# A change to a kernel

A Trainium2 kernel in raw Bass. Each change is traced through the code before it is run; then its result is given, and at the end why.

## The inputs

From the reference program:

~~~python
kernel_name = 'mk_xattn_ffn_d1_seqx_r4_282c24'
~~~

The reference program's inputs, by name, type and shape:

~~~text
x: float32 [32, 256, 256]
ctx_1024: float32 [32, 120, 256]
L0_xattn_Wq: float32 [256, 256]
L0_xattn_Wk: float32 [256, 256]
L0_xattn_Wv: float32 [256, 256]
L0_xattn_Wp: float32 [256, 256]
L0_xattn_bp: float32 [256]
L0_ffn_norm_weight: float32 [256]
L0_ffn_router_weight: float32 [16, 256]
L0_ffn_router_bias: float32 [16]
L0_ffn_fc1_weight: float32 [16, 1024, 256]
L0_ffn_fc1_bias: float32 [16, 1024]
L0_ffn_fc2_weight: float32 [16, 256, 1024]
L0_ffn_fc2_bias: float32 [16, 256]
~~~

## The kernel

This version passes the check below. Parts that the changes do not touch are left out, as marked.

~~~python
import concourse.bass as bass
from concourse import mybir
from contextlib import ExitStack
FP32 = mybir.dt.float32
FP32R = mybir.dt.float32r
BF16 = mybir.dt.bfloat16
FP16 = mybir.dt.float16
I32 = mybir.dt.int32
U32 = mybir.dt.uint32
ALU = mybir.AluOpType
ACT = mybir.ActivationFunctionType
AX = mybir.AxisListType
P = 128
B, S, D = 32, 256, 256
M = 120
H, DH = 16, 16
KD = D // P
TB = S // P
N = B * S
NT = N // P
E = 16
F = 1024
KF = F // P
CAP = N // E
NC = 8
CT = N // NC
TC = NT // NC
GT = CAP // P
EG = 4
SA, SB = 32, 16
EPS = 1e-5
SCALE = DH ** -0.5
HP = P // 2
HN, HALVES, HE = 4, 2, 2
MAX_ROW = 3
NQ = TB * HN
# ... lines 37 to 42 stand in the diff
    def pair(name, shape, dt):
        return [sb(f"{name}{u}", shape, dt) for u in range(2)]
    wq_sb, wk_sb, wv_sb, wp_sb = (sb(n, [P, KD, D], FP32) for n in ("wq_sb", "wk_sb", "wv_sb", "wp_sb"))
    bp_sb = sb("bp_sb", [P, D], FP32)
    nw_sb = sb("nw_sb", [P, KD], FP32)
    rw_sb = sb("rw_sb", [P, KD, E], FP32)
    rb_sb = sb("rb_sb", [P, E], FP32)
    minus_half = sb("minus_half", [P, TB], FP32)
    warm = sb("warm", [P, 1], FP32)
    no_max = sb("no_max", [H, S], FP32)
    ones = sb("ones", [HALVES, H * M], FP32)
    X = pair("X", [P, TB, D], FP32)
    XB = pair("XB", [P, TB, D], FP32)
    CTX = pair("CTX", [P, KD, M], FP32)
# ... lines 57 to 64 left out
    VA = pair("VA", [P, H, DH, 2], FP32)
    NM = pair("NM", [P, TB, H], FP32)
    NMT = sb("NMT", [H, S], FP32R)
    PT = pair("PT", [P, H, S], FP32)
# ... lines 69 to 112 left out
    pool_passed, dve_passed, sp_passed = sem("pool_passed"), sem("dve_passed"), sem("sp_passed")
    def wait(eng, s, value):
        if not isinstance(value, int) or value > 0:
            eng.wait_ge(s, value)
    def known(b):
        return isinstance(b, int)
# ... lines 119 to 121 left out
    def run(eng, step, first, last):
        lo = last + 2 + (last + 2) % 2
        hi = (B + first) // 2 * 2
        for s in range(first, lo):
            step(s // 2, s % 2)
        with eng.Fori(lo // 2, hi // 2) as i:
# ... lines 128 to 133 left out
    def _(sp):
# ... lines 135 to 155 left out
        def hold(s, value):
            wait(sp, s, value)
            if not known(value):
                sp.sem_inc(sp_passed, 1)
        def step(i, c):
# ... lines 161 to 218 left out
            def store_xn2():
                b, u, j, live = batch(i, c, 4)
                if live:
                    hold(xn2_ready, b + 1)
                    sp.dma_start(xn_table.rearrange("(p t) d -> p t d", t=NT)[:, bass.ds(TB * b, TB), :],
# ... lines 224 to 243 left out
    def _(pool):
# ... lines 245 to 254 left out
        def step(i, c):
            def deviations(off, mv, ve, rstd, scale, add, stats_ready, ve_ready, rstd_ready):
                b, u, j, live = batch(i, c, off)
                if live:
                    pool.wait_ge(stats_ready, b + 1)
                    pool.sem_inc(pool_passed, 1)
# ... lines 261 to 263 left out
            def normalise(src, mv, rstd, dst, ready):
                pool.sem_inc(pool_passed, 1)
                for t in range(TB):
                    ins = pool.tensor_scalar(dst[:, t, :], src[:, t, :], mv[:, t, 0:1], rstd[:, t:t + 1],
                                             ALU.subtract, ALU.mult)
# ... lines 269 to 307 left out
    def _(act):
        act.wait_ge(pool_const, NCONST)
        act.activation(warm[:, :], minus_half[:, 0:1], ACT.Exp)
        def step(i, c):
# ... lines 312 to 318 left out
            def keep_pv(half, ready):
                b, u, j, live = batch(i, c, 0)
                if live:
                    act.wait_ge(pv_done, HN * b + 2 * (half + 1))
                    wait(act, oc_moved, 16 * b)
                    wait(act, rc_moved, 16 * b)
                    act.activation(PVS[:, half, :], pv_bank[half][:, :], ACT.Copy).then_inc(ready, 1)
            def rows():
                b, u, j, live = batch(i, c, -2)
                if live:
                    act.wait_ge(xnT_done, b + 1)
                    wait(act, q_done, b - 1)
                    act.activation(XNT[u][:, :, :], xn_bank[:, :], ACT.Copy).then_inc(xnT_ready, 1)
            def maxima():
                b, u, j, live = batch(i, c, -1)
                if live:
# ... lines 335 to 338 left out
                    act.activation(NMT[:, :], max_bank[0:H, 0:S], ACT.Copy).then_inc(nmT_ready, 1)
            def queries():
                b, u, j, live = batch(i, c, -2)
                if live:
# ... lines 343 to 346 left out
                    act.activation(QH[:, :, :], query_bank[:, :], ACT.Copy).then_inc(qh_ready, 1)
            def values():
                b, u, j, live = batch(i, c, -1)
                if live:
                    act.wait_ge(v_done, b + 1)
                    wait(act, pv_done, HN * (b - 1))
                    act.activation(VA[u][0:M, :, :, 0], value_bank[0:M, 0:D], ACT.Copy).then_inc(va_ready, 1)
            def keys():
                b, u, j, live = batch(i, c, -2)
                if live:
# ... lines 357 to 362 left out
                    for f in range(HALVES):
                        ins = act.activation(KH[HP * f:HP * (f + 1), f, :, :], key_bank[HP * f:HP * (f + 1), 0:HE * M], ACT.Copy)
                    ins.then_inc(kh_ready, 1)
            def rows2():
                b, u, j, live = batch(i, c, 3)
                if live:
# ... lines 369 to 372 left out
                    for k in range(KD):
                        ins = act.activation(XN2T[u][:, k, :], xn2_bank[:, k * S:(k + 1) * S], ACT.Copy, scale=nw_sb[:, k:k + 1])
# ... lines 375 to 393 left out
    def _(dve):
# ... lines 395 to 399 left out
        def step(i, c):
            def statistics(src, bn, mv, t0, stats_a, ready):
                for t in range(TB):
                    dve.bn_stats(bn[:, t, :], src[:, t, :]).then_inc(stats_a, 1)
                dve.wait_ge(stats_a, t0)
                dve.sem_inc(dve_passed, 1)
# ... lines 406 to 415 left out
            def low_queries():
                b, u, j, live = batch(i, c, -2)
                if live:
# ... lines 419 to 422 left out
                    dve.tensor_tensor(QL[:, :, :], query_bank[:, :].rearrange("p (e q) -> p e q", q=S),
                                      QH[:, :, :].bitcast(FP32), ALU.subtract).then_inc(ql_ready, 1)
# ... lines 425 to 437 left out
            def low_keys():
                b, u, j, live = batch(i, c, -3)
                if live:
# ... lines 441 to 444 left out
                    for f in range(HALVES):
                        own = slice(HP * f, HP * (f + 1))
                        ins = dve.tensor_tensor(KL[own, f, :, :], key_bank[own, 0:HE * M].rearrange("p (e m) -> p e m", m=M),
                                                KH[own, f, :, :].bitcast(FP32), ALU.subtract)
# ... lines 449 to 483 left out
    def _(pe):
        pe.wait_ge(pool_const, 2)
        pe.wait_ge(wk_loaded, 16)
        def step(i, c):
            def transpose_rows(dst, src, done):
                for k in range(KD):
                    for t in range(TB):
                        ins = pe.transpose(dst[:, k * S + t * P:k * S + (t + 1) * P], src[:, t, k * P:(k + 1) * P],
# ... lines 492 to 559 left out
            def maxima():
                b, u, j, live = batch(i, c, -1)
                if live:
# ... lines 563 to 567 left out
                    for t in range(TB):
                        ins = pe.transpose(max_bank[0:H, t * P:(t + 1) * P], NM[u][:, t, :], ident[:, :])
                    ins.then_inc(nmT_done, 1)
            def scores(n, off):
                b, u, j, live = batch(i, c, off)
                if live:
                    if n == 0:
                        pe.wait_ge(max_moved[u], 16 * (j + 1))
                    wait(pe, exp_ready, H // HE * b + 2 * n)
                    for e in range(HE):
                        for f in range(HALVES):
                            own = slice(HP * f, HP * (f + 1))
# ... lines 580 to 582 left out
            def weigh(k, off):
                b, u, j, live = batch(i, c, off)
                if live:
# ... lines 586 to 596 left out
                    pe.wait_ge(exp_ready, H // HE * b + 2 * (k + 1))
# ... lines 598 to 664 left out
def search_constants(pool, consts, same_e, same_e_below, same_e16, zero_row):
# ... lines 666 to 668 left out
    for k in range(-(NC - 1), NC):
# ... lines 670 to 677 left out
def sum_experts(eng, tree, src, ready):
    for k, dst in enumerate(tree):
# ... lines 680 to 682 left out
        eng.tensor_tensor(dst[:, :, :], src[:, :, 0:w], src[:, :, w:2 * w], ALU.add).then_inc(ready, 1)
        src = dst
def search_phase(nc, ctx, sem, bank, ident, L, probs, front, slot_table, first_ranks, w1T, b1, w2T, nw, same_e, same_e_below, same_e16, zero_row):
# ... lines 686 to 688 left out
    LP = sb("LP", [P, TC, NC * E], FP32)
# ... lines 690 to 692 left out
    prefix, chosen = front["prefix"], front["chosen"]
# ... lines 694 to 699 left out
    tree = [sb(f"tree{k}", [P, NT, E >> (k + 1)], FP32) for k in range(4)]
    expl = sb("expl", [P, NT, E], FP32)
    mx, rsm = sb("mx", [P, NT, 1], FP32), sb("rsm", [P, NT, 1], FP32)
    logits_t = bank[0:2]
    cnt_bank = bank[2]
    lp_ready, lt_done = sem("lp_ready"), sem("lt_done")
    step_dve, bit_ready = sem("step_dve"), sem("bit_ready")
    count_ready, total_done = sem("count_ready"), sem("total_done")
    mx_ready, lx_ready, ex_ready = sem("mx_ready"), sem("lx_ready"), sem("ex_ready")
    sum_ready, rsm_ready, probs_ready = sem("sum_ready"), sem("rsm_ready"), sem("probs_ready")
    prefix_ready = sem("prefix_ready")
    block = ctx.enter_context(nc.Block())
    @block.sync
    def _(sp):
        sp.dma_start(front["W1"][:, :, :], w1T[0:1, :, :].rearrange("o (k p) f -> p (o k) f", p=P)) \
            .then_inc(front["w1_loaded"], 16)
        sp.dma_start(front["W2"][:, :, :], w2T[0:1, :, :].rearrange("o (k p) d -> p (o k) d", p=P)) \
# ... lines 717 to 729 stand in the diff
        pool.tensor_tensor(expl[:, :, :], L[:, :, :], mx[:, :, :].to_broadcast([P, NT, E]), ALU.subtract) \
# ... lines 731 to 740 stand in the diff
    @block.scalar
# ... lines 742 to 750 stand in the diff
        def then(ins):
            n[0] += 1
            ins.then_inc(step_dve, 1)
            dve.wait_ge(step_dve, n[0])
        dve.tensor_copy(LP[:, :, :].rearrange("p j (c e) -> p j c e", e=E),
                        L[:, :, :].rearrange("p (c j) e -> p j c e", j=TC)).then_inc(lp_ready, 1)
        dve.tensor_reduce(mx[:, :, 0], L[:, :, :], axis=AX.X, op=ALU.max).then_inc(mx_ready, 1)
        dve.wait_ge(lt_done, 1)
        for j in range(2):
            ins = dve.tensor_copy(LT[:, 512 * j:512 * (j + 1)], logits_t[j][:, :])
        then(ins)
        dve.tensor_scalar(junk[:, :], LT[:, :], 0.0, None, ALU.is_ge, ALU.add, accum_out=count16[:, :]) \
            .then_inc(count_ready, 1)
        dve.memset(bit[0][:, :], 1 << 30).then_inc(bit_ready, 1)
# ... lines 765 to 786 left out
        with dve.Fori(0, 31 // ROUNDS) as turn:
# ... lines 788 to 799 left out
        dve.sem_inc(count_ready, 1)
# ... lines 801 to 805 left out
        then(dve.tensor_tensor_scan(prefix[:, :], eq[:, :], zero_row[:, :], need[:, 3:4], ALU.add, ALU.add))
        then(dve.scalar_tensor_tensor(eq[:, :], prefix[:, :], need[:, 4:5], eq[:, :], ALU.is_le, ALU.mult))
        then(dve.tensor_tensor(chosen[:, :], gt[:, :], eq[:, :], ALU.add))
        dve.tensor_tensor_scan(prefix[:, :], chosen[:, :], zero_row[:, :], need[:, 6:7], ALU.add, ALU.add) \
            .then_inc(prefix_ready, 1)
    @block.tensor
    def _(pe):
# ... lines 813 to 822 left out
        with pe.Fori(1, 32 // ROUNDS) as turn:
# ... lines 824 to 828 left out
def front_tensors(nc, ctx, sem):
    def sb(name, shape, dt):
        return ctx.enter_context(nc.sbuf_tensor(name, shape, dt))
    return {
        "W1": sb("W1", [P, KD, F], FP32), "W2": sb("W2", [P, KF, D], FP32),
        "W1H": sb("W1H", [P, KD, F], FP32R), "W1L": sb("W1L", [P, KD, F], FP32R),
        "W2H": sb("W2H", [P, KF, D], FP32R), "W2L": sb("W2L", [P, KF, D], FP32R),
        "B1": sb("B1", [P, E * KF], FP32), "NW": sb("NW", [P, KD], FP32),
        "w1_loaded": sem("w1_loaded"), "w2_loaded": sem("w2_loaded"), "c_loaded": sem("c_loaded"),
        "w1h_ready": sem("w1h_ready"), "w1l_ready": sem("w1l_ready"),
        "w2h_ready": sem("w2h_ready"), "w2l_ready": sem("w2l_ready"),
        "prefix": sb("prefix", [P, CT], FP32), "chosen": sb("chosen", [P, CT], FP32),
        "first_stored": sem("first_stored"), "ranks_stored": sem("ranks_stored"),
    }
def expert_phase(nc, ctx, sem, bank, ident, probs, front, slot_table, first_ranks, first_gates, xn_table, w1T, w2T, b2, out):
# ... lines 844 to 847 left out
    W1, W2, W1H, W1L, W2H, W2L, B1, NW = (front[n] for n in ("W1", "W2", "W1H", "W1L", "W2H", "W2L", "B1", "NW"))
    prefix, chosen, first_stored, ranks_stored = (front[n] for n in ("prefix", "chosen", "first_stored", "ranks_stored"))
    XG = pair("XG", [P, GT, D], FP32)
    p_row = sb("p_row", [P, P], FP32)
    s_col = sb("s_col", [P, GT], FP32)
    first_row = sb("first_row", [P, 1, E], FP32)
    ones16 = sb("ones16", [P, P], FP16)
    spread = sb("spread", [P, E, NC, TC], FP16)
    ends = sb("ends", [P, E, NT], FP16)
    below = sb("below", [P, GT, EG, NT], FP16)
    tile_of = sb("tile_of", [P, E, GT], FP32)
    row_f, row_of = sb("row_f", [P, E, GT], FP32), sb("row_of", [P, E + 2, GT], I32)
    RK, RI = pair("RK", [P, GT, 2 * P], FP32), pair("RI", [P, GT], I32)
    FR, first_place = pair("FR", [P, GT, P], FP32), pair("first_place", [P, GT], FP32)
    before, picked = pair("before", [P, GT, P], FP16), pair("picked", [P, GT, P], FP32)
    place = pair("place", [P, GT], FP32)
    G = pair("G", [P, GT], FP32)
    all_gates = sb("all_gates", [P, E, GT], FP32)
    out_row = sb("out_row", [P, E, GT], I32)
    gate_total, no_gate, gate_sum, gate_scale = (sb(n, [P, NT, 1], FP32) for n in
                                                 ("gate_total", "no_gate", "gate_sum", "gate_scale"))
    B2 = pair("B2", [P, D], FP32)
    II, IO = pair("II", [P, GT], I32), pair("IO", [P, GT], I32)
    GK = pair("GK", [P, GT], FP32)
    XTH, XTL = pair("XTH", [P, KD, CAP], FP32R), pair("XTL", [P, KD, CAP], FP32R)
    HF = [sb(f"HF{n}", [P, CAP], FP32) for n in range(4)]
    HH, HL = pair("HH", [P, KF, CAP], FP32R), pair("HL", [P, KF, CAP], FP32R)
    Y0 = sb("Y0", [P, GT, D], FP32)
    C = pair("C", [P, GT, D], FP32)
# ... lines 877 to 879 left out
    xt_bank = bank[0:2]
    h_bank = bank[2:6]
    y_bank = bank[6:8]
    ends_bank, taken_bank, gates_bank = bank[2:4], bank[6:8], bank[6:8]
    b2_loaded = [sem(f"b2_loaded{u}") for u in range(2)]
    w1_loaded, w2_loaded, c_loaded = front["w1_loaded"], front["w2_loaded"], front["c_loaded"]
    w1h_ready, w1l_ready, w2h_ready, w2l_ready = (front[n] for n in ("w1h_ready", "w1l_ready", "w2h_ready", "w2l_ready"))
    gathered = [sem(f"gathered{u}") for u in range(2)]
    first_ranked = [sem(f"first_ranked{u}") for u in range(2)]
    first_gated = [sem(f"first_gated{u}") for u in range(2)]
    ranked = [sem(f"ranked{u}") for u in range(2)]
    rank_consts, spread_ready, ends_done, ends_ready = (sem(n) for n in ("rank_consts", "spread_ready", "ends_done", "ends_ready"))
    below_ready, tile_ready, row_ready = sem("below_ready"), sem("tile_ready"), sem("row_ready")
    ri_ready, place_ready, idx_ready = sem("ri_ready"), sem("place_ready"), sem("idx_ready")
# ... lines 894 to 900 stand in the diff
    added, gk_ready = sem("added"), sem("gk_ready")
    y_half, c_half = sem("y_half"), sem("c_half")
    pool_passed, dve_passed = sem("pool_passed_e"), sem("dve_passed_e")
    block = ctx.enter_context(nc.Block())
# ... lines 905 to 911 stand in the diff
            sp.wait_ge(w2l_ready, e)
            sp.dma_start(W2[:, :, :], w2T[bass.ds(e, 1), :, :].rearrange("o (k p) d -> p (o k) d", p=P)) \
                .then_inc(w2_loaded, 16)
        def load_b(e, u, first=False):
# ... lines 916 to 928 stand in the diff
                         gates_t[E * c:E * (c + 1), :, :]).then_inc(gates_stored, 16)
        with sp.Fori(1, E // 2) as i:
            for u in range(2):
                load_1(2 * i + u)
                load_2(2 * i + u)
                load_b(2 * i + u, u)
    @block.gpsimd
    def _(pool):
        def lookup(dst, table, rows, done):
            for g in range(GT):
                pool.indirect_dma_start(out=dst[:, g, :], out_offset=None, in_=table,
                                        in_offset=bass.IndirectOffsetOnAxis(ap=rows[:, g:g + 1], axis=0)).then_inc(done, 16)
        def ranks(i, u):
            e = 2 * i + u
            pool.wait_ge(ri_ready, e - 1)
            pool.sem_inc(pool_passed, 1)
            lookup(RK[u], slot_table, RI[u], ranked[u])
        def gather(i, u):
            e = 2 * i + u
            pool.wait_ge(idx_ready, e + 1)
            pool.wait_ge(xt_done, e - 1)
            pool.sem_inc(pool_passed, 1)
            lookup(XG[u], xn_table, II[u], gathered[u])
        def add_up(i, u, first):
            e = 2 * i + u
            pool.wait_ge(c_ready, e + 1)
            if not first:
                pool.wait_ge(added, 16 * GT * e)
            pool.sem_inc(pool_passed, 1)
            for g in range(GT):
                pool.indirect_dma_start(out=out, in_=C[u][:, g, :], in_offset=None, compute_op=ALU.add,
                                        out_offset=bass.IndirectOffsetOnAxis(ap=IO[u][:, g:g + 1], axis=0)) \
                    .then_inc(added, 16)
        pool.iota(s_col[:, :], pattern=[[1, GT]], base=0, channel_multiplier=GT,
                  allow_small_or_imprecise_dtypes=True).then_inc(rank_consts, 1)
        pool.iota(first_row[:, :, :], pattern=[[0, 1], [NT, E]], base=0, channel_multiplier=0,
                  allow_small_or_imprecise_dtypes=True).then_inc(rank_consts, 1)
        pool.iota(p_row[:, :], pattern=[[1, P]], base=0, channel_multiplier=0,
                  allow_small_or_imprecise_dtypes=True).then_inc(rank_consts, 1)
        pool.memset(row_of[:, E:E + 2, :], 0).then_inc(rank_consts, 1)
        pool.wait_ge(first_stored, 32)
        pool.wait_ge(row_ready, 1)
        for u in range(2):
            lookup(FR[u], first_ranks, row_of[:, u, :], first_ranked[u])
# ... lines 973 to 993 stand in the diff
        add_up(E // 2 - 1, 0, False)
        for half, ready, count in ((0, c_half, 1), (1, c_ready, E)):
            pool.wait_ge(ready, count)
            if half == 0:
                pool.wait_ge(added, 16 * GT * (E - 1))
            pool.sem_inc(pool_passed, 1)
            for g in range(2 * half, 2 * half + 2):
                pool.indirect_dma_start(out=out, in_=C[1][:, g, :], in_offset=None, compute_op=ALU.add,
                                        out_offset=bass.IndirectOffsetOnAxis(ap=IO[1][:, g:g + 1], axis=0)) \
                    .then_inc(added, 16)
        pool.wait_ge(added, 16 * GT * E)
    @block.vector
    def _(dve):
        def ends_of(g):
            es = slice(EG * g, EG * (g + 1))
            dve.tensor_copy(ends[:, es, :], ends_bank[g // 2][:, g % 2 * EG * NT:(g % 2 + 1) * EG * NT]
                            .rearrange("p (e t) -> p e t", t=NT)).then_inc(ends_ready, 1)
        def tiles(g):
            es = slice(EG * g, EG * (g + 1))
            dve.wait_ge(ends_ready, g + 1)
            for r in range(GT):
# ... lines 1015 to 1020 left out
            dve.tensor_tensor(row_f[:, es, :], tile_of[:, es, :],
                              first_row[:, :, es].rearrange("p o e -> p e o").to_broadcast([P, EG, GT]), ALU.add) \
                .then_inc(tile_ready, 1)
            dve.wait_ge(tile_ready, 2 * g + 2)
            dve.tensor_copy(row_of[:, es, :], row_f[:, es, :]).then_inc(row_ready, 1)
        def gate_values():
# ... lines 1027 to 1039 left out
            dve.reciprocal(gate_scale[:, :, :], gate_sum[:, :, :]).then_inc(gate_step, 1)
            dve.wait_ge(gate_step, 5)
            dve.tensor_tensor(gates[:, :, :].rearrange("p j (c e) -> p c j e", e=E), probs[:, :, :].rearrange("p (c j) e -> p c j e", j=TC),
                              gate_scale[:, :, :].rearrange("p (c j) o -> p c j o", j=TC).to_broadcast([P, NC, TC, E]),
                              ALU.mult).then_inc(gates_ready, 1)
        def keep_gate_rows():
            dve.wait_ge(gates_t_done, 1)
            for k in range(2):
                ins = dve.tensor_copy(gates_t[:, TC // 2 * k:TC // 2 * (k + 1), :],
                                      gates_bank[k][:, :].rearrange("p (j q) -> p j q", q=P))
            ins.then_inc(gates_t_ready, 1)
        def next_rows(e, u):
            dve.tensor_copy(RI[u][:, :], row_of[:, bass.ds(e + 2, 1), :].rearrange("p o r -> p (o r)")).then_inc(ri_ready, 1)
        def numbers(e, u, at):
            tile = tile_of[:, bass.ds(e, 1), :].rearrange("p o r -> p (o r)")
# ... lines 1055 to 1065 stand in the diff
                                               ALU.is_equal, ALU.mult, accum_out=G[u][:, r:r + 1])
            ins.then_inc(gate_picked, 1)
            dve.wait_ge(gate_picked, e + 1)
# ... lines 1069 to 1098 stand in the diff
                dve.wait_ge(y_done, e)
            dve.tensor_tensor(W2L[:, :, :], W2[:, :, :], W2H[:, :, :].bitcast(FP32), ALU.subtract).then_inc(w2l_ready, 1)
        def columns(i, u):
            e = 2 * i + u
            dve.wait_ge(xt_done, e + 1)
            for k in range(KD):
                ins = dve.tensor_scalar(XTH[u][:, k, :], xt_bank[k][:, :], NW[:, k:k + 1], None, ALU.mult)
            ins.then_inc(xth_ready, 1)
            dve.wait_ge(xth_ready, e + 1)
            for k in range(KD):
# ... lines 1109 to 1117 stand in the diff
        def contributions(i, u, first=False):
            e = 2 * i + u
            if not first:
                dve.wait_ge(added, 16 * GT * (e - 1))
            if not first or u:
                dve.wait_ge(c_ready, e)
            dve.wait_ge(gate_found, e + 1)
            dve.tensor_copy(GK[u][:, :], all_gates[:, bass.ds(e, 1), :].rearrange("p o g -> p (o g)")).then_inc(gk_ready, 1)
            dve.wait_ge(idx_ready, e + 1)
            dve.tensor_copy(IO[u][:, :], out_row[:, bass.ds(e, 1), :].rearrange("p o g -> p (o g)"))
            dve.wait_ge(y_done, e + 1)
            dve.wait_ge(b2_loaded[u], 16 * (i + 1))
            for j in range(2):
                ins = dve.tensor_tensor(Y0[:, 2 * j:2 * j + 2, :], y_bank[j][:, :].rearrange("p (g d) -> p g d", d=D),
                                        B2[u][:, :].rearrange("p (o d) -> p o d", o=1).to_broadcast([P, 2, D]), ALU.add)
            ins.then_inc(y0_ready, 1)
            dve.wait_ge(y0_ready, e + 1)
            dve.wait_ge(gk_ready, e + 1)
            for g in range(GT):
                ins = dve.tensor_scalar(C[u][:, g, :], Y0[:, g, :], GK[u][:, g:g + 1], None, ALU.mult)
# ... lines 1138 to 1147 stand in the diff
        dve.memset(ones16[:, :], 1.0)
        dve.tensor_tensor(spread[:, :, :, :], ident[:, :].rearrange("p (c e o) -> p e c o", e=E, o=1).to_broadcast([P, E, NC, TC]),
                          prefix[:, P - 1:CT:P].rearrange("p (a b j) -> p a b j", a=1, b=1).to_broadcast([P, E, NC, TC]),
                          ALU.mult).then_inc(spread_ready, 1)
        dve.wait_ge(rank_consts, 4)
        dve.wait_ge(ends_done, 1)
        ends_of(0)
        tiles(0)
        for g in range(1, E // EG):
            ends_of(g)
        for g in range(1, E // EG):
            tiles(g)
        find_first(0)
        find_first(1)
        gate_values()
# ... lines 1163 to 1177 stand in the diff
            turn(i, 0)
            turn(i, 1)
        turn(E // 2 - 1, 0)
        turn(E // 2 - 1, 1, ahead=False)
        split_2(E - 1)
        contributions(E // 2 - 1, 0)
        dve.wait_ge(added, 16 * GT * (E - 2))
        dve.wait_ge(c_ready, E - 1)
        dve.wait_ge(idx_ready, E)
        dve.tensor_copy(IO[1][:, :], out_row[:, E - 1, :])
        dve.wait_ge(gate_found, E)
        dve.tensor_copy(GK[1][:, :], all_gates[:, E - 1, :]).then_inc(gk_ready, 1)
        dve.wait_ge(gk_ready, E)
        dve.wait_ge(b2_loaded[1], 16 * (E // 2))
        for half, done, count in ((0, y_half, 1), (1, y_done, E)):
            dve.wait_ge(done, count)
            dve.tensor_tensor(Y0[:, 2 * half:2 * half + 2, :], y_bank[half][:, :].rearrange("p (g d) -> p g d", d=D),
                              B2[1][:, :].rearrange("p (o d) -> p o d", o=1).to_broadcast([P, 2, D]), ALU.add) \
                .then_inc(y0_ready, 1)
            dve.wait_ge(y0_ready, E + half)
            for g in range(2 * half, 2 * half + 2):
                ins = dve.tensor_scalar(C[1][:, g, :], Y0[:, g, :], GK[1][:, g:g + 1], None, ALU.mult)
            ins.then_inc((c_half, c_ready)[half], 1)
# ... lines 1201 to 1211 stand in the diff
                act.wait_ge(y_done, e)
            act.activation(W2H[:, :, :], W2[:, :, :], ACT.Copy).then_inc(w2h_ready, 1)
        def hidden(i, u, first):
            e = 2 * i + u
            def high(f):
                act.wait_ge(hf_ready, KF * e + (f + 1))
                act.activation(HH[u][:, f, :], HF[f % 4][:, :], ACT.Copy).then_inc(hh_ready, 1)
            for f in range(KF):
                act.wait_ge(h_done, KF * e + (f + 1))
                if not isinstance(e, int) or e > 0 or f >= 4:
                    act.wait_ge(hl_ready, KF * e + (f - 3))
                act.activation(HF[f % 4][:, :], h_bank[f % 4][:, :], ACT.Gelu,
                               bias=B1[:, bass.ds(KF * e + f, 1)]).then_inc(hf_ready, 1)
                if f == 0 and not first:
# ... lines 1226 to 1238 stand in the diff
    @block.tensor
    def _(pe):
        def columns(i, u, first):
            e = 2 * i + u
            pe.wait_ge(gathered[u], 16 * GT * (i + 1))
            if not first:
                pe.wait_ge(xt_ready, e)
            for k in range(KD):
                for g in range(GT):
                    ins = pe.transpose(xt_bank[k][:, g * P:(g + 1) * P], XG[u][:, g, k * P:(k + 1) * P], ident[:, :])
            ins.then_inc(xt_done, 1)
        def three(o, wh, wl, xh, xl, first, last):
# ... lines 1251 to 1261 stand in the diff
                    w = slice(f * P, (f + 1) * P)
                    ins = three(h_bank[f % 4][:, :], W1H[:, k, w], W1L[:, k, w], XTH[u][:, k, :], XTL[u][:, k, :],
                                k == 0, k == KD - 1)
                ins.then_inc(h_done, 1)
        def down(i, u, first):
            e = 2 * i + u
            if not first:
                pe.wait_ge(y0_ready, e)
            pe.wait_ge(w2l_ready, e + 1)
            pe.wait_ge(hl_ready, KF * (e + 1))
            for g in range(GT):
                for f in range(KF):
                    w = slice(g * P, (g + 1) * P)
                    ins = three(y_bank[g // 2][:, (g % 2) * D:(g % 2 + 1) * D], HH[u][:, f, w], HL[u][:, f, w],
                                W2H[:, f, :], W2L[:, f, :], f == 0, f == KF - 1)
                if isinstance(e, int) and e == E - 1 and g == 1:
                    ins.then_inc(y_half, 1)
            ins.then_inc(y_done, 1)
        pe.wait_ge(spread_ready, 1)
        for k in range(2):
            ins = pe.matmul(ends_bank[k][:, :], ones16[:, :],
                            spread[:, E // 2 * k:E // 2 * (k + 1), :, :].rearrange("p e c j -> p (e c j)"), start=True, stop=True)
        ins.then_inc(ends_done, 1)
        for j in range(TC):
            ins = pe.transpose(taken_bank[j // 4][:, P * (j % 4):P * (j % 4 + 1)], chosen[:, P * j:P * (j + 1)], ident[:, :])
        ins.then_inc(taken_done, 1)
        columns(0, 0, True)
        pe.wait_ge(gates_ready, 1)
# ... lines 1290 to 1297 stand in the diff
        with pe.Fori(1, E // 2 - 1) as i:
            up(i, 0, False)
            columns(i, 1, False)
            down(i - 1, 1, False)
            up(i, 1, False)
            columns(i + 1, 0, False)
            down(i, 0, False)
        up(E // 2 - 1, 0, False)
        columns(E // 2 - 1, 1, False)
        down(E // 2 - 2, 1, False)
        up(E // 2 - 1, 1, False)
        down(E // 2 - 1, 0, False)
        down(E // 2 - 1, 1, False)
# ... lines 1311 to 1318 stand in the diff
        bank = [ctx.enter_context(nc.psum_tensor(f"bank{n}", [P, 512], FP32)) for n in range(8)]
        ident = ctx.enter_context(nc.sbuf_tensor("ident", [P, P], FP32))
        L = ctx.enter_context(nc.sbuf_tensor("L", [P, NT, E], FP32))
        search_consts = [ctx.enter_context(nc.sbuf_tensor(name, shape, dt)) for name, shape, dt in
                         (("same_e", [P, P], FP32), ("same_e_below", [P, P], FP32), ("same_e16", [P, P], FP16),
                          ("zero_row", [P, CT], FP32))]
        with ExitStack() as phase:
            attention_phase(nc, phase, sem, bank, ident, L, search_consts, x, ctxT, wq, wk, wv, wp, bp, nw, rw, rb, out, xn_table)
        with ExitStack() as routed:
            probs = routed.enter_context(nc.sbuf_tensor("probs", [P, NT, E], FP32))
            front = front_tensors(nc, routed, sem)
            with ExitStack() as phase:
                search_phase(nc, phase, sem, bank, ident, L, probs, front, slot_table, first_ranks, w1T, b1, w2T, nw,
                             *search_consts)
            with ExitStack() as phase:
                expert_phase(nc, phase, sem, bank, ident, probs, front, slot_table, first_ranks, first_gates, xn_table,
                             w1T, w2T, b2, out.rearrange("b s d -> (b s) d"))
def kernel(**inputs):
# ... lines 1337 to 1342 left out
    laid = {
# ... lines 1344 to 1351 left out
        "w1T": t(np.transpose(inputs["L0_ffn_fc1_weight"], (0, 2, 1))),
        "b1": t(np.transpose(np.reshape(inputs["L0_ffn_fc1_bias"], (E * KF, P)))),
        "w2T": t(np.transpose(inputs["L0_ffn_fc2_weight"], (0, 2, 1))),
# ... lines 1355 to 1357 left out
    args = [nc.dram_tensor(f"{name}_dram", a.shape, mybir.dt.from_np(a.dtype), kind="ExternalInput").ap()
            for name, a in laid.items()]
    out = nc.dram_tensor("out_dram", (B, S, D), FP32, kind="ExternalOutput").ap()
# ... lines 1361 to 1363 left out
~~~

## The check

Each version is built for the chip and then run in the instruction-level simulator with its race detector on. The run must end, and the outputs must be finite and agree with the reference within bounds. A version can fail by a data race, a semaphore race, a deadlock, NaN or inf, wrong values, a read of memory that it has not written, or a refusal by the build. The simulator fills memory that was never written with NaN and refuses most reads of bytes that still belong to an earlier tile.

## Change 1, to the kernel above

~~~diff
--- before.py
+++ after.py
@@ -37,6 +37,7 @@
 NCONST = 7
 GMAX = float(CAP) - 0.5
 ROUNDS = 8
+FE = 4
 def attention_phase(nc, ctx, sem, bank, ident, L, search_consts, x, ctxT, wq, wk, wv, wp, bp, nw, rw, rb, out, xn_table):
     def sb(name, shape, dt):
         return ctx.enter_context(nc.sbuf_tensor(name, shape, dt))
@@ -717,13 +718,16 @@
             .then_inc(front["w2_loaded"], 16)
         sp.dma_start(front["NW"][:, :], nw).then_inc(front["c_loaded"], 16)
         sp.dma_start(front["B1"][:, :], b1).then_inc(front["c_loaded"], 16)
+        sp.wait_ge(front["w1l_ready"], 2)
+        sp.dma_start(front["W1"][:, :, :], w1T[1:2, :, :].rearrange("o (k p) f -> p (o k) f", p=P)) \
+            .then_inc(front["w1_loaded"], 16)
+        sp.wait_ge(front["w2l_ready"], 1)
+        sp.dma_start(front["W2"][:, :, :], w2T[1:2, :, :].rearrange("o (k p) d -> p (o k) d", p=P)) \
+            .then_inc(front["w2_loaded"], 16)
         sp.wait_ge(prefix_ready, 1)
         for e in range(2):
-            sp.dma_start(first_ranks.rearrange("(e c j) p -> e c (j p)", e=2, c=NC)[e], prefix[e:P:E, :]) \
+            sp.dma_start(first_ranks.rearrange("(e c j) p -> e c (j p)", e=FE, c=NC)[e], prefix[e:P:E, :]) \
                 .then_inc(front["first_stored"], 16)
-        for c in range(NC):
-            sp.dma_start(slot_table.rearrange("(e c j) w -> c e j w", e=E, c=NC)[c, :, :, 0:P],
-                         prefix[E * c:E * (c + 1), :].rearrange("e (j p) -> e j p", p=P)).then_inc(front["ranks_stored"], 16)
     @block.gpsimd
     def _(pool):
         pool.wait_ge(mx_ready, 1)
@@ -731,10 +735,10 @@
             .then_inc(lx_ready, 1)
         pool.wait_ge(ex_ready, 1)
         sum_experts(pool, tree, expl, sum_ready)
-        for w in ("1", "2"):
-            pool.wait_ge(front[f"w{w}h_ready"], 1)
+        for w, parts in (("1", 2), ("2", 1)):
+            pool.wait_ge(front[f"w{w}h_ready"], parts)
             pool.tensor_tensor(front[f"W{w}L"][:, :, :], front[f"W{w}"][:, :, :], front[f"W{w}H"][:, :, :].bitcast(FP32),
-                               ALU.subtract).then_inc(front[f"w{w}l_ready"], 1)
+                               ALU.subtract).then_inc(front[f"w{w}l_ready"], parts)
         pool.wait_ge(rsm_ready, 1)
         pool.tensor_tensor(probs[:, :, :], expl[:, :, :], rsm[:, :, :].to_broadcast([P, NT, E]), ALU.mult) \
             .then_inc(probs_ready, 1)
@@ -742,9 +746,9 @@
     def _(act):
         act.wait_ge(lx_ready, 1)
         act.activation(expl[:, :, :], expl[:, :, :], ACT.Exp).then_inc(ex_ready, 1)
-        for w in ("1", "2"):
+        for w, parts in (("1", 2), ("2", 1)):
             act.wait_ge(front[f"w{w}_loaded"], 16)
-            act.activation(front[f"W{w}H"][:, :, :], front[f"W{w}"][:, :, :], ACT.Copy).then_inc(front[f"w{w}h_ready"], 1)
+            act.activation(front[f"W{w}H"][:, :, :], front[f"W{w}"][:, :, :], ACT.Copy).then_inc(front[f"w{w}h_ready"], parts)
     @block.vector
     def _(dve):
         n = [0]
@@ -894,7 +898,7 @@
     gate_picked, gate_found = sem("gate_picked"), sem("gate_found")
     taken_done, gate_step, gates_ready = sem("taken_done"), sem("gate_step"), sem("gates_ready")
     gates_t_done, gates_t_ready, gates_stored = sem("gates_t_done"), sem("gates_t_ready"), sem("gates_stored")
-    first_gates_stored = sem("first_gates_stored")
+    first_gates_stored, later_stored = sem("first_gates_stored"), sem("later_stored")
     xt_done, xth_ready, xt_ready = sem("xt_done"), sem("xth_ready"), sem("xt_ready")
     h_done, hf_ready, hh_ready, hl_ready = sem("h_done"), sem("hf_ready"), sem("hh_ready"), sem("hl_ready")
     y_done, y0_ready, c_ready = sem("y_done"), sem("y0_ready"), sem("c_ready")
@@ -905,7 +909,7 @@
     @block.sync
     def _(sp):
         def load_1(e):
-            sp.wait_ge(w1l_ready, e)
+            sp.wait_ge(w1l_ready, 2 * e)
             sp.dma_start(W1[:, :, :], w1T[bass.ds(e, 1), :, :].rearrange("o (k p) f -> p (o k) f", p=P)) \
                 .then_inc(w1_loaded, 16)
         def load_2(e):
@@ -916,13 +920,17 @@
             if not first:
                 sp.wait_ge(y0_ready, e - 1)
             sp.dma_start(B2[u][:, :], b2[bass.ds(e, 1), :].to_broadcast([P, D])).then_inc(b2_loaded[u], 16)
-        load_1(1)
+        for e in range(2, FE):
+            sp.dma_start(first_ranks.rearrange("(e c j) p -> e c (j p)", e=FE, c=NC)[e], prefix[e:P:E, :]) \
+                .then_inc(later_stored, 16)
         load_b(0, 0, True)
         load_b(1, 1, True)
-        load_2(1)
+        for c in range(NC):
+            sp.dma_start(slot_table.rearrange("(e c j) w -> c e j w", e=E, c=NC)[c, :, :, 0:P],
+                         prefix[E * c:E * (c + 1), :].rearrange("e (j p) -> e j p", p=P)).then_inc(ranks_stored, 16)
         sp.wait_ge(gates_t_ready, 1)
-        for e in range(2):
-            sp.dma_start(first_gates.rearrange("(e c j) p -> e c (j p)", e=2, c=NC)[e],
+        for e in range(FE):
+            sp.dma_start(first_gates.rearrange("(e c j) p -> e c (j p)", e=FE, c=NC)[e],
                          gates_t[e:P:E, :, :].rearrange("c j p -> c (j p)")).then_inc(first_gates_stored, 16)
         for c in range(NC):
             sp.dma_start(slot_table.rearrange("(e c j) w -> c e j w", e=E, c=NC)[c, :, :, P:2 * P],
@@ -973,21 +981,36 @@
         for u in range(2):
             pool.wait_ge(idx_ready, u + 1)
             lookup(XG[u], xn_table, II[u], gathered[u])
-        pool.wait_ge(first_gates_stored, 32)
+        pool.wait_ge(later_stored, 16 * (FE - 2))
+        for u in range(2):
+            lookup(RK[u][:, :, 0:P], first_ranks, row_of[:, 2 + u, :], ranked[u])
+        gather(1, 0)
+        pool.wait_ge(first_gates_stored, 16 * FE)
         for u in range(2):
             lookup(FR[u], first_gates, row_of[:, u, :], first_gated[u])
+        for u in range(2):
+            lookup(RK[u][:, :, P:2 * P], first_gates, row_of[:, 2 + u, :], ranked[u])
+        gather(1, 1)
         pool.wait_ge(ranks_stored, 16 * NC)
         pool.wait_ge(gates_stored, 16 * NC)
-        ranks(1, 0)
-        ranks(1, 1)
-        gather(1, 0)
-        with pool.Fori(1, E // 2 - 1) as i:
-            gather(i, 1)
-            ranks(i + 1, 0)
+        ranks(2, 0)
+        ranks(2, 1)
+        add_up(0, 0, True)
+        gather(2, 0)
+        ranks(3, 0)
+        add_up(0, 1, False)
+        gather(2, 1)
+        with pool.Fori(2, E // 2 - 2) as i:
+            ranks(i + 1, 1)
             add_up(i - 1, 0, False)
             gather(i + 1, 0)
-            ranks(i + 1, 1)
+            ranks(i + 2, 0)
             add_up(i - 1, 1, False)
+            gather(i + 1, 1)
+        ranks(E // 2 - 1, 1)
+        add_up(E // 2 - 3, 0, False)
+        gather(E // 2 - 1, 0)
+        add_up(E // 2 - 3, 1, False)
         gather(E // 2 - 1, 1)
         add_up(E // 2 - 2, 0, False)
         add_up(E // 2 - 2, 1, False)
@@ -1055,11 +1078,12 @@
             dve.scalar_tensor_tensor(II[u][:, :], at[u][:, :], float(NT), tile, ALU.mult, ALU.add)
             dve.scalar_tensor_tensor(out_row[:, bass.ds(e, 1), :].rearrange("p o r -> p (o r)"), tile, float(P), at[u][:, :],
                                      ALU.mult, ALU.add).then_inc(idx_ready, 1)
-        def count(u, src, at):
-            for r in range(GT):
+        def count(u, src, at, rs):
+            for r in rs:
                 ins = dve.tensor_scalar(before[u][:, r, :], src[u][:, r, 0:P], s_col[:, r:r + 1], None, ALU.is_le, ALU.add,
                                         accum_out=at[u][:, r:r + 1])
-            ins.then_inc(place_ready, 1)
+            if r == GT - 1:
+                ins.then_inc(place_ready, 1)
         def pick(e, u, src, at):
             for r in range(GT):
                 ins = dve.scalar_tensor_tensor(picked[u][:, r, :], p_row[:, :], at[u][:, r:r + 1], src[:, r, :],
@@ -1069,30 +1093,35 @@
             return dve.tensor_copy(all_gates[:, bass.ds(e, 1), :].rearrange("p o r -> p (o r)"), G[u][:, :])
         def find_first(u):
             dve.wait_ge(first_ranked[u], 16 * GT)
-            count(u, FR, first_place)
+            count(u, FR, first_place, range(GT))
             next_rows(u, u)
             dve.wait_ge(place_ready, u + 1)
             numbers(u, u, first_place)
         def pick_first(u):
             dve.wait_ge(first_gated[u], 16 * GT)
             pick(u, u, FR[u], first_place).then_inc(gate_found, 1)
-        def find(i, u):
+        def find(i, u, r):
+            if r == 0:
+                dve.wait_ge(ranked[u], 16 * GT if isinstance(i, int) and i == 1 else 16 * GT * (i + 1))
+                dve.sem_inc(dve_passed, 1)
+            count(u, RK, place, (r,))
+            if r == GT - 1:
+                dve.wait_ge(gathered[u], 16 * GT * i)
+                dve.wait_ge(place_ready, 2 * i + u + 1)
+                numbers(2 * i + u, u, place)
+        def find_gates(i, u):
             e = 2 * i + u
-            dve.wait_ge(ranked[u], 16 * GT * i)
+            dve.wait_ge(ranked[u], 16 * GT * (i + 1))
             dve.sem_inc(dve_passed, 1)
-            count(u, RK, place)
-            dve.wait_ge(gathered[u], 16 * GT * i)
-            dve.wait_ge(place_ready, e + 1)
-            numbers(e, u, place)
             pick(e, u, RK[u][:, :, P:2 * P], place).then_inc(gate_found, 1)
             if not isinstance(e, int) or e + 2 < E:
                 dve.wait_ge(gate_found, e + 1)
                 next_rows(e, u)
-        def split_1(e, first=False):
-            dve.wait_ge(w1h_ready, e + 1)
-            if not first:
-                dve.wait_ge(h_done, KF * e)
-            dve.tensor_tensor(W1L[:, :, :], W1[:, :, :], W1H[:, :, :].bitcast(FP32), ALU.subtract).then_inc(w1l_ready, 1)
+        def split_1(e, half):
+            fs = slice(F // 2 * half, F // 2 * (half + 1))
+            dve.wait_ge(w1h_ready, 2 * e + half + 1)
+            dve.wait_ge(h_done, KF * e - KF // 2 * (1 - half))
+            dve.tensor_tensor(W1L[:, :, fs], W1[:, :, fs], W1H[:, :, fs].bitcast(FP32), ALU.subtract).then_inc(w1l_ready, 1)
         def split_2(e, first=False):
             dve.wait_ge(w2h_ready, e + 1)
             if not first:
@@ -1109,9 +1138,15 @@
                 ins = dve.scalar_tensor_tensor(XTL[u][:, k, :], xt_bank[k][:, :], NW[:, k:k + 1],
                                                XTH[u][:, k, :].bitcast(FP32), ALU.mult, ALU.subtract)
             ins.then_inc(xt_ready, 1)
-        def hidden(i, u):
+        def hidden(i, u, first=False):
             e = 2 * i + u
             for f in range(KF):
+                if first and f == KF // 2:
+                    columns(0, 1)
+                if first and f == KF - 1:
+                    split_1(1, 0)
+                if f >= KF - GT and (not isinstance(e, int) or e + 2 < E):
+                    find(i + 1, u, f - (KF - GT))
                 dve.wait_ge(hh_ready, KF * e + (f + 1))
                 dve.tensor_tensor(HL[u][:, f, :], HF[f % 4][:, :], HH[u][:, f, :].bitcast(FP32), ALU.subtract) \
                     .then_inc(hl_ready, 1)
@@ -1138,10 +1173,11 @@
             ins.then_inc(c_ready, 1)
         def turn(i, u, ahead=True, first=False):
             e = 2 * i + u
-            split_1(e)
+            split_1(e, 0)
+            split_1(e, 1)
+            columns(i, u)
             if ahead:
-                find(i + u, 1 - u)
-            columns(i, u)
+                find_gates(i + u, 1 - u)
             contributions(i - 1, u, first)
             split_2(e - 1)
             hidden(i, u)
@@ -1163,15 +1199,14 @@
         dve.wait_ge(c_loaded, 32)
         columns(0, 0)
         keep_gate_rows()
-        hidden(0, 0)
-        split_1(1)
-        columns(0, 1)
+        hidden(0, 0, True)
+        split_1(1, 1)
+        hidden(0, 1)
         pick_first(0)
         pick_first(1)
-        find(1, 0)
+        find_gates(1, 0)
         dve.wait_ge(gates_stored, 16 * NC)
-        dve.wait_ge(first_gates_stored, 32)
-        hidden(0, 1)
+        dve.wait_ge(first_gates_stored, 16 * FE)
         turn(1, 0, first=True)
         turn(1, 1, first=True)
         with dve.Fori(2, E // 2 - 1) as i:
@@ -1201,11 +1236,11 @@
     @block.scalar
     def _(act):
         act.wait_ge(c_loaded, 32)
-        def split_1(e, first=False):
+        def split_1(e, half):
+            fs = slice(F // 2 * half, F // 2 * (half + 1))
             act.wait_ge(w1_loaded, 16 * (e + 1))
-            if not first:
-                act.wait_ge(h_done, KF * e)
-            act.activation(W1H[:, :, :], W1[:, :, :], ACT.Copy).then_inc(w1h_ready, 1)
+            act.wait_ge(h_done, KF * e - KF // 2 * (1 - half))
+            act.activation(W1H[:, :, fs], W1[:, :, fs], ACT.Copy).then_inc(w1h_ready, 1)
         def split_2(e, first=False):
             act.wait_ge(w2_loaded, 16 * (e + 1))
             if not first:
@@ -1226,13 +1261,16 @@
                     act.wait_ge(y_done, e - 1)
                 if f:
                     high(f - 1)
+                if first and e == 0 and f == KF - 2:
+                    split_1(1, 0)
             high(KF - 1)
         hidden(0, 0, True)
-        split_1(1)
+        split_1(1, 1)
         hidden(0, 1, True)
         with act.Fori(1, E // 2) as i:
             for u in range(2):
-                split_1(2 * i + u)
+                split_1(2 * i + u, 0)
+                split_1(2 * i + u, 1)
                 split_2(2 * i + (u - 1))
                 hidden(i, u, False)
         split_2(E - 1)
@@ -1251,11 +1289,14 @@
             pe.matmul(o, wh, xh, start=first, stop=False)
             pe.matmul(o, wh, xl, start=False, stop=False)
             return pe.matmul(o, wl, xh, start=False, stop=last)
-        def up(i, u, first):
+        def up(i, u, first, mid=False):
             e = 2 * i + u
             pe.wait_ge(xt_ready, e + 1)
-            pe.wait_ge(w1l_ready, e + 1)
             for f in range(KF):
+                if f % (KF // 2) == 0:
+                    pe.wait_ge(w1l_ready, 2 * e + 2 * f // KF + 1)
+                if mid and f == KF // 2:
+                    columns(0, 1, False)
                 if not first or f >= 4:
                     pe.wait_ge(hf_ready, KF * e + (f - 3))
                 for k in range(KD):
@@ -1290,8 +1331,7 @@
         for j in range(TC):
             ins = pe.transpose(gates_bank[j // 4][:, P * (j % 4):P * (j % 4 + 1)], gates[:, j, :], ident[:, :])
         ins.then_inc(gates_t_done, 1)
-        up(0, 0, True)
-        columns(0, 1, False)
+        up(0, 0, True, mid=True)
         up(0, 1, False)
         columns(1, 0, False)
         down(0, 0, True)
@@ -1311,8 +1351,8 @@
 def program(nc, x, ctxT, wq, wk, wv, wp, bp, nw, rw, rb, w1T, b1, w2T, b2, out):
     xn_table = nc.dram_tensor("xn_table", [N, D], FP32, kind="Internal").ap()
     slot_table = nc.dram_tensor("slot_table", [E * NT, 2 * P], FP32, kind="Internal").ap()
-    first_ranks = nc.dram_tensor("first_ranks", [2 * NT, P], FP32, kind="Internal").ap()
-    first_gates = nc.dram_tensor("first_gates", [2 * NT, P], FP32, kind="Internal").ap()
+    first_ranks = nc.dram_tensor("first_ranks", [FE * NT, P], FP32, kind="Internal").ap()
+    first_gates = nc.dram_tensor("first_gates", [FE * NT, P], FP32, kind="Internal").ap()
     with ExitStack() as ctx:
         def sem(name):
             return ctx.enter_context(nc.semaphore(name))
~~~

### Trace

1. Hunks in order.
- `FE = 4` is added.
- Search SP: W1 and W2 for expert 1 load early. `first_ranks` has FE rows of experts. The `slot_table` rank store leaves.
- Search Pool/ScalarE: `w1h_ready`, `w1l_ready` rise by 2 for expert 0.
- Semaphore `later_stored` is new.
- Expert SP: `load_1` waits `2 * e`; `load_1(1)`, `load_2(1)` go; stores of `first_ranks` 2..3, the moved `slot_table` store, and FE `first_gates` stores appear.
- Pool: RK is filled for experts 2 and 3 from `first_ranks` (columns 0:P) and `first_gates` (P:2P), both on `ranked[u]`; gather, ranks and add_up are reordered.
- VectorE: `count` by r, `find` split from `find_gates`, `split_1` by halves, `hidden` carries `columns(0, 1)`, `split_1(1, 0)` and `find`.
- ScalarE: `split_1` by halves. PE: `up` waits per half and has `mid`. DRAM tables grow.

2. W1 early load. SP waits `w1l_ready` 2, which Pool raises after reading W1; Pool had waited `w1h_ready` 2, so ScalarE's read is over too. W2 uses `w2l_ready` 1. Both semaphores and tensors belong to `front`, so they outlive the search phase. The next `load_1(2)` waits 4, which is expert 1's two halves. This closes. Increments of 2 on a compute instruction: the Trainium skill's overview page lists compute increments as 1; no printed line shows a refusal, so a small doubt stays.

3. Halves of W1. With KF = 8, ScalarE `split_1(1, 0)` waits `h_done` 8 - 4 = 4, and half 0 (columns 0..511) is read by f = 0..3 only. Half 1 waits 8. VectorE waits `w1h_ready` 3, then 4. PE for e = 1 waits 2 + 0 + 1 = 3 at f = 0 and 4 at f = 4. For e = 15 the values are 31 and 32. They agree.

4. Can the first turn hang? PE issues f = 0..3 of `up(0, 0)`, then `columns(0, 1)` needs `gathered[1]` 64 and `xt_ready` 1, both earlier. VectorE at f = 4 needs `xt_done` 2, which follows. ScalarE at f = 6 needs `hl_ready` 3, gives `high(5)`, then `split_1(1, 0)` gives `w1h_ready` 3; VectorE at f = 7 waits for exactly that. `find(1, 0, 0)` at f = 4 needs `ranked[0]` 64, from Pool after `later_stored` 32, from SP's first two stores. No cycle.

5. Pool order afterwards. `gather(1, 0)` needs `idx_ready` 3, from `find(1, 0, 3)`. `gather(1, 1)` needs 4, from `hidden(0, 1)`. `ranks(2, 0)` needs `ri_ready` 3: two from `find_first` and one from `find_gates(1, 0)`. `ranks(2, 1)` needs 4, from `turn(1, 0)` before its hidden. `add_up(0, 0)` needs `c_ready` 1 in that turn; `gather(2, 0)` needs `idx_ready` 5 from `hidden(1, 0)`. `ranks(3, 0)` needs 5 from `turn(1, 1)`. Loop i = 2: `ranks(3, 1)` 6 and `gather(3, 0)` 7 come from `turn(2, 0)`; `ranks(4, 0)` 7 and `gather(3, 1)` 8 from `turn(2, 1)`. Loop i = 5 ends with `ranks(7, 0)` and `gather(6, 1)`; the tail issues `ranks(7, 1)`, both gathers of 7 and the add_ups of 5 and 6, then `add_up(7, 0)`. Every expert is covered once and no wait looks backwards.

6. `ranked[u]` counts: expert 2+u takes 64 for ranks plus 64 for gates, then 64 per expert. `find(1, u, 0)` waits 64, `find_gates(1, u)` 128, `find(2, u, 0)` 192, `find(7, u, 0)` 512. Totals match. Overwriting RK: `ranks(2, 0)` follows `ri_ready` 3, which follows the wait on `gate_found` 3, so both reads are over. `place[0]` is rewritten by `find(2, 0)` in `hidden(1, 0)`, after `find_gates(1, 0)`. Closed.

7. Does the wait at 64 identify the rank lookups? Pool issues `lookup(RK[u][:, :, 0:P], first_ranks, ...)` for u = 0 and 1 on `ranked[u]`, then `gather(1, 0)`, then `wait_ge(first_gates_stored, 64)`, the FR lookups, then `lookup(RK[u][:, :, P:2 * P], first_gates, ...)` on the same `ranked[u]`.
For u = 0, `gather(1, 0)` waits `idx_ready` 3, raised in `numbers(2, ...)` after VectorE saw `ranked[0]` 64. The gate lookups come after that, so ordered.
For u = 1, `idx_ready` 3 says nothing of `ranked[1]`. `first_gates_stored` depends on `gates_t_ready`, raised by `keep_gate_rows` before `hidden(0, 0)`. VectorE's wait on `ranked[1]` 64 stands in `hidden(0, 1)` at f = 4. Pool never waits on `ranked[1]`. So four rank lookups and four gate lookups may be in flight together on one semaphore, and 64 can be made of parts of both.

8. Could the shared Pool queue order them? The Trainium skill's DMA page says two DMAs through one queue are not ordered in completion, and that two in flight on one semaphore let a wait pass before the first has landed, with one semaphore per in-flight slot as the rule. So `find(1, 1, 0)` may run `count` on RK[1][:, 0, 0:P] before those bytes land. In likely timing the rank lookups are long done, so the values would come out right; the ordering is still absent. This is a semaphore race at its root. The 128 wait in `find_gates(1, 1)` is whole.

9. Remaining places. Stores of `first_ranks` experts 2..3 run beside FR lookups of experts 0..1: the rows named by `row_of[:, u, :]` lie in u * NT .. u * NT + 63, so the bytes are disjoint. `row_of[:, 2 + u, :]` is written by `tiles(0)` (EG = 4), covered by `row_ready` 1. FR is refilled after `idx_ready` 2, past `count`. `slot_table` ranks and gates are both waited on, 16 * NC each. II[u] is rewritten after `gathered[u]` 64 * i. `count` raises `place_ready` once, at r = 3. These close.

10. Weighing: counts, halves and hand-offs hold, and no deadlock shows. The one open place is `ranked[1]`: DVE's wait for 64 can be met by increments of the later gate lookups, which nothing orders behind that wait or behind the earlier lookups. The forecast is a semaphore race on that wait, with a pass possible should the detector take Pool's queue as ordered.

Verdict before the run: it fails with a semaphore race (chance of passing: 36 in 100).

### Result

The version failed with a semaphore race.

~~~text
SemaphoreRace: DVE (I-4821) waits for semaphore $194 ranked1 >= 64, which can be met by Pool (I-4221) (incremented it to 16), Pool (I-4224) (incremented it to 32), Pool (I-4227) (incremented it to 48), Pool (I-4230) (incremented it to 64) and also by Pool (I-4285) (incremented it to 80), Pool (I-4288) (incremented it to 96), Pool (I-4291) (incremented it to 112), Pool (I-4294) (incremented it to 128): on hardware the wait may pass after either.
~~~

## Trying a fix

Step 7 found this fault. The increments to 16 through 64 are Pool's four rank lookups on `ranked[1]`; those to 80 through 128 are its gate lookups, and DVE's wait for 64 stands in `find(1, 1, 0)`. The repair can place the gate increments after the counted ones. A Pool wait before each gate group does this.

~~~diff
--- before.py
+++ after.py
@@ -990,4 +990,5 @@
             lookup(FR[u], first_gates, row_of[:, u, :], first_gated[u])
         for u in range(2):
+            pool.wait_ge(ranked[u], 16 * GT)
             lookup(RK[u][:, :, P:2 * P], first_gates, row_of[:, 2 + u, :], ranked[u])
         gather(1, 1)
~~~

Pool's wait can be met only by the four rank lookups, since the gate lookups are issued after it, so their increments to 128 come after the 64 that DVE counts. The lookups waited for are already issued and need nothing further from Pool, so no cycle arises, and no total changes. For `ranked[0]` the wait is redundant. The remaining risk is a second fault in the reordered hand-offs that this message hid. Chance of passing: 82 in 100.

The patched version passed the check.

The run confirms that Pool's wait for 64 before the gate lookups closes the race and that the rest of the change passes the check; the patched version was not run on a chip. It cures the fault and keeps the change. For `u = 1` it gives up the overlap of the rank lookups with the gate lookups; for `u = 0` it adds no order. By the same rule a semaphore of their own for the rank lookups would also do, with the counts of the other waits on `ranked[u]` changed to match.

## Why change 1 failed

An increment that a wait did not count, and that could fill its count in place of a counted one, is harmless only when it is ordered after that wait or after the increments that the wait counted. The Trainium skill's DMA page gives the ground: two DMAs in flight on one semaphore can fill its count together.

Before the change one lookup of `slot_table` fetched ranks and gates, and the next on that semaphore waited `ri_ready`, raised after the consumer's wait.

A chip can be harmed: `count` could read ranks that have not landed (not run).

The trace in hindsight. Step 7 decided it, by asking for each `u` what holds Pool between the two groups. For `ranked[u]`, step 6 matched totals (64, 128, 192, 512), which are right on recount but do not show who can supply the first 64. The result settles the doubt in step 10 about Pool's queue: the checker does not take it as ordering these lookups' increments of `ranked[1]` for that wait. The doubt in step 2 about increments of 2 is settled for the build and the simulator, since the patched version keeps them and passed. Step 8's "In likely timing the rank lookups are long done" was a guess that no chip run shows.

To carry over. When a change splits one transfer into two groups of DMAs on the same semaphore and a wait counts the first group alone, check for each buffer that the second group is held back by something that follows either the consumer's wait for the first group or that group's completion; matching totals do not show it.
